# A change to a kernel

A Trainium2 kernel in raw Bass. Each change is traced through the code before it is run; then its result is given, and at the end why.

## The inputs

From the reference program:

~~~python
kernel_name = 'mk_audio_tower_d1_tok_audfeat256_r4_fd8a9b'
~~~

The reference program's inputs, by name, type and shape:

~~~text
x: float32 [4, 750, 64]
L0_tok_W_qry: float32 [64, 64]
L0_tok_W_key: float32 [64, 64]
L0_tok_v: float32 [64]
L0_tok_b: float32 [64]
L0_attn_ln1_g: float32 [64]
L0_attn_ln1_b: float32 [64]
L0_attn_qkv_w: float32 [64, 192]
L0_attn_qkv_b: float32 [192]
L0_attn_bias_table: float32 [1023]
L0_attn_scale: float32 []
L0_attn_proj_w: float32 [64, 64]
L0_attn_proj_b: float32 [64]
L0_attn_ln2_g: float32 [64]
L0_attn_ln2_b: float32 [64]
L0_ffn_gate_w: float32 [64, 8]
L0_ffn_gate_b: float32 [8]
L0_ffn_W1: float32 [8, 64, 128]
L0_ffn_b1: float32 [8, 128]
L0_ffn_W2: float32 [8, 128, 64]
L0_ffn_b2: float32 [8, 64]
~~~

## The kernel

This version passes the check below. Parts that the changes do not touch are left out, as marked.

~~~python
from contextlib import ExitStack
import concourse.bass as bass
from concourse import mybir
ALU = mybir.AluOpType
ACT = mybir.ActivationFunctionType
AX = mybir.AxisListType
F32 = mybir.dt.float32
F32R = mybir.dt.float32r
B, L, C = 4, 750, 64
WIN = 9
NW = L - WIN + 1
P = 14 * WIN
NT = -(-NW // P)
NP = NT * P
HALF = NP // 2
TAIL = WIN - 1
GROUPS = NP // WIN + 1
TW = GROUPS * WIN
QKW = 776
# ... lines 20 to 27 left out
MH = NW // 2
LEAD = 2 * NW - 2 - (TABLE - 1)
ZW = (NT - 1) * P + NW
# ... lines 31 to 36 stand in the diff
        return
    eng.wait_ge(sem, value)
def by_slot(*batches):
    slots = {}
    for b, parts in enumerate(batches):
        for part, slot in enumerate(parts):
            slots.setdefault(slot, []).append((b, part))
    return slots
def audio_tower(nc, xrow, xcol, w_qry, w_key, tok_v, tok_b, ln1_g, ln1_b, qkv_w, qkv_b, rtable, scale,
                proj_w, proj_b, ln2_g, ln2_b, gate_w, gate_b, w1, b1, w2, b2, out):
    with ExitStack() as ctx:
        def sb(name, shape, dt=F32):
            return ctx.enter_context(nc.sbuf_tensor(name, shape, dt))
        def sem(name):
            return ctx.enter_context(nc.semaphore(name))
        ps = ctx.enter_context(nc.psum_tensor("ps", [128, 8, 512], F32))
        table_ext = nc.dram_tensor("table_ext", (EXT,), F32)
        def f32(t):
            return t.bitcast(F32)
        ident = sb("ident", [128, 128])
# ... lines 57 to 76 left out
        projb = sb("projb", [P, 1, C])
# ... lines 78 to 90 left out
        xT = sb("xT", [128, 2, NP])
        qbuf, kbuf = sb("qbuf", [128, 2, QKW]), sb("kbuf", [128, 2, QKW])
        ts = sb("ts", [128, 2, RC, TW])
        th, tl = sb("th", [128, 2, RC, TW + 1], F32R), sb("tl", [128, 2, RC, TW + 1], F32R)
        frow = sb("frow", [4 * WIN, NP])
# ... lines 96 to 101 left out
        h0 = sb("h0", [P, B, NT, C])
        st = sb("st", [P, 2, 2 * NT, 6])
        ln = sb("ln", [P, 2, 8, 2 * NT])
# ... lines 105 to 117 stand in the diff
            .rearrange("p (b i c) -> p b i c", b=B, c=C)
        n3 = [n1[:, n % 2, :, :, :] for n in range(B)]
        pt = sb("pt", [P, 6, NT, E])
# ... lines 121 to 126 left out
        cwS = tl_f[0:P, 0:B * NP]
        qH = th_f[:, 0:B * NP].rearrange("p (b n) -> p b n", b=B)
        qL = [(tl_f if b < 2 else th_f)[:, (B + b % 2) * NP:(B + b % 2 + 1) * NP] for b in range(B)]
        RG, RW = 4, 8
        ge = kbuf.ap().rearrange("p j n -> p (j n)")[:, 0:RG * HALF].rearrange("p (k n) -> p k n", k=RG)
        gw = ts_f[:, 0:RW * HALF].rearrange("p (k n) -> p k n", k=RW)
        ysb = ts_f[:, RW * HALF:(RW + 2) * HALF].rearrange("p (k n) -> p k n", k=2)
        yo = h0
        x_in = [sem("x_in0"), sem("x_in1")]
        xrow_in, tokw_in, attw_in, ffnw_in = sem("xrow_in"), sem("tokw_in"), sem("attw_in"), sem("ffnw_in")
        ext_out, hankel_in, stored = sem("ext_out"), sem("hankel_in"), sem("stored")
        pad_set, blank_set, ident_set, const_set, edge_set, mask_step, b2_blank = (
            sem("pad_set"), sem("blank_set"), sem("ident_set"), sem("const_set"), sem("edge_set"),
            sem("mask_step"), sem("b2_blank"))
        prep_dve, prep_mm, prep_act, prep_pool = sem("prep_dve"), sem("prep_mm"), sem("prep_act"), sem("prep_pool")
        qk_mm, k_ev, q_ev = sem("qk_mm"), sem("k_ev"), sem("q_ev")
        sum_dve, sum_pool, tanh_h, tanh_f, tl_dve, f_mm = (
            sem("sum_dve"), sem("sum_pool"), sem("tanh_h"), sem("tanh_f"), sem("tl_dve"), sem("f_mm"))
        smax_chain, shifted, wexp, aw_done = sem("smax_chain"), sem("shifted"), sem("wexp"), sem("aw_done")
        f_copied, fT_mm, h0_off, s2_pow, s3_pow = (
            sem("f_copied"), sem("fT_mm"), sem("h0_off"), sem("s2_pow"), sem("s3_pow"))
        n3T_mm, lg_mm, lg_read, cwT_mm, b2_mm = sem("n3T_mm"), sem("lg_mm"), sem("lg_read"), sem("cwT_mm"), sem("b2_mm")
        tokv_in, tanh_w = sem("tokv_in"), sem("tanh_w")
        n1_even, n1_odd = sem("n1_even"), sem("n1_odd")
# ... lines 151 to 171 stand in the diff
        KC = 2 * B * E
        block = ctx.enter_context(nc.Block())
# ... lines 174 to 192 stand in the diff
        def cols(t):
            return t.rearrange("p (h n) -> p h n", h=2)
        @block.sync
        def _(sp):
# ... lines 197 to 201 left out
            for hf in range(2):
                rows = slice(C * hf, C * hf + C)
                sp.dma_start(wk2[rows, rows], w_key).then_inc(tokw_in, 16)
                sp.dma_start(wq2[rows, rows], w_qry).then_inc(tokw_in, 16)
            for hf in range(2):
                rows = slice(C * hf, C * hf + C)
# ... lines 208 to 210 left out
            for hf in range(2):
                rows = slice(C * hf, C * hf + C)
# ... lines 213 to 244 left out
            for b in range(B):
                sp.wait_ge(y_sum, 2 * (b + 1))
                sp.dma_start(out[b, 0:(NT - 1) * P, :].rearrange("(i p) c -> p i c", p=P),
                             yo[0:P, b, 0:NT - 1, :]).then_inc(stored, 16)
                sp.dma_start(out[b, (NT - 1) * P:NW, :], yo[0:NW - (NT - 1) * P, b, NT - 1, :]).then_inc(stored, 16)
            sp.wait_ge(stored, 32 * B)
# ... lines 251 to 258 left out
        def _(pool):
# ... lines 260 to 262 left out
            nc.gpsimd.memset(ident[:, :], 0.0).then_inc(mask_step, 1)
# ... lines 264 to 266 left out
            nc.gpsimd.affine_select(out=ident[:, :], in_=ident[:, :], compare_op=ALU.not_equal, fill=1.0, base=0,
                                    pattern=[[-1, 128]], channel_multiplier=1).then_inc(ident_set, 1)
# ... lines 269 to 297 left out
            for j in range(2):
# ... lines 299 to 302 left out
                nc.gpsimd.tensor_tensor(w[:, 6, :], w[:, 0, :], w[:, 5, :], ALU.mult).then_inc(ln1_pow, 1)
# ... lines 304 to 307 left out
            for half in (slice(0, E // 2), slice(E // 2, E)):
# ... lines 309 to 312 left out
            for b in range(B):
                nc.gpsimd.tensor_tensor(h0[:, b, :, :], h0[:, b, :, :], b2b[:, :, :].to_broadcast([P, NT, C]),
                                        ALU.add).then_inc(h0_off, 1)
            pool.wait_ge(h0_off, B)
            links = [0]
            def link(ins):
                links[0] += 1
                ins.then_inc(pool_chain, 1)
                pool.wait_ge(pool_chain, links[0])
            def post(b, part):
                def wide(t):
                    return t[:, :, :].to_broadcast([P, NT, C])
                def rows(t):
# ... lines 326 to 360 stand in the diff
                for b, part in POOL_POST.get(S0 + k, ()):
                    post(b, part)
        @block.vector
        def _(dve):
            nc.vector.memset(xT[:, :, L:NP], 0.0).then_inc(pad_set, 1)
# ... lines 366 to 370 left out
            for j in range(2):
                nc.vector.memset(qbuf[:, j, 0:4], 0.0)
                nc.vector.memset(qbuf[:, j, 4 + NP:QKW], 0.0)
                if j == 1:
                    nc.vector.memset(kbuf[:, j, NP:QKW], 0.0)
            nc.vector.memset(awE[:, :, :, :], 0.0)
            nc.vector.memset(kbuf[:, 0, NP:QKW], 0.0).then_inc(edge_set, 1)
# ... lines 378 to 383 left out
            nc.vector.tensor_copy(v_high, v2[:, :].unsqueeze(1).to_broadcast(nine)).then_inc(prep_dve, 1)
            dve.wait_ge(prep_dve, 1)
            nc.vector.tensor_tensor(v_low, v2[:, :].unsqueeze(1).to_broadcast(nine), f32(v_high),
                                    ALU.subtract).then_inc(prep_dve, 1)
            def queries(j):
                dve.wait_ge(qk_mm, j + 1)
                nc.vector.tensor_scalar(cols(qbuf[:, j, 4:4 + NP]), halves(6), tokb[:, 0:1], None,
                                        ALU.add).then_inc(q_ev, 1)
            def weights():
                dve.wait_ge(attw_in, ATTW)
                w = wqkv[:, 0:2 * C].rearrange("p (n c) -> p n c", n=2).unsqueeze(2).to_broadcast([128, 2, 2, C])
                nc.vector.tensor_scalar(wqk[:, :, :, :], w, gcol[:, 0:1], None, ALU.mult).then_inc(prep_dve, 1)
                dve.wait_ge(prep_dve, 3)
                flat_w = wqk[:, :, :, :].rearrange("p n d c -> p n (d c)")
                nc.vector.tensor_copy(wqk_h[:, :, :], flat_w).then_inc(prep_dve, 1)
                dve.wait_ge(prep_dve, 4)
                nc.vector.tensor_tensor(wqk_l[:, :, :], flat_w, f32(wqk_h[:, :, :]),
                                        ALU.subtract).then_inc(prep_dve, 1)
            def weights_out():
                dve.wait_ge(prep_mm, 3)
                dve.wait_ge(prep_act, 1)
                nc.vector.tensor_tensor(qkc[:, :], ps[:, 6, 0:2], qkb[:, :], ALU.add).then_inc(prep_dve, 1)
                nc.vector.tensor_tensor(tvc[:, :], ps[0:C, 6, 2:3], bvc[:, :], ALU.add).then_inc(prep_dve, 1)
            def values_folded():
                dve.wait_ge(prep_mm, 4)
                dve.wait_ge(ffnw_in, FFNW)
                nc.vector.tensor_scalar(wvp[:, :], ps[:, 6, 128:128 + C], gcol[:, 0:1], scalec[:, 0:1], ALU.mult,
                                        ALU.mult).then_inc(prep_dve, 1)
                dve.wait_ge(prep_dve, 8)
                nc.vector.tensor_copy(wvp_h[:, :], wvp[:, :]).then_inc(prep_dve, 1)
                dve.wait_ge(prep_dve, 9)
                nc.vector.tensor_tensor(wvp_l[:, :], wvp[:, :], f32(wvp_h[:, :]), ALU.subtract).then_inc(prep_dve, 1)
                nc.vector.scalar_tensor_tensor(out=projb[:, 0, :], in0=ps[0:P, 6, 256:256 + C],
                                               scalar=scalec[0:P, 0:1], in1=projb[:, 0, :], op0=ALU.mult,
                                               op1=ALU.add).then_inc(prep_dve, 1)
            def window_softmax(j):
# ... lines 420 to 428 left out
                nc.vector.tensor_tensor(es[:, j, :, :], es[:, j, :, :],
                                        mx[:, j, :].unsqueeze(2).to_broadcast([P, 2 * NT, WIN]),
                                        ALU.subtract).then_inc(shifted, 1)
            def window_weights(j):
# ... lines 433 to 443 left out
                nc.vector.tensor_reduce(mx[:, j, :], es[:, j, :, :], AX.X, ALU.add).then_inc(smax_chain, 1)
# ... lines 445 to 448 left out
            for k in range(KCH + 1):
# ... lines 450 to 459 left out
                if k == 0:
                    queries(1)
                    nc.vector.memset(pr[:, :, NW:NP], 0.0).then_inc(edge_set, 1)
                    weights()
                if k >= 1:
# ... lines 465 to 468 left out
                    nc.vector.tensor_tensor(tl[:, n, RP, 0:TW], ts[:, n, RP, :], f32(th[:, n, RP, 0:TW]),
                                            ALU.subtract).then_inc(tl_dve, 1)
# ... lines 471 to 499 left out
            def first_rows(j):
                for hf in range(2):
# ... lines 502 to 504 left out
                    r = rs[:, j, NT * hf:NT * hf + NT].unsqueeze(2).to_broadcast([P, NT, C])
                    nc.vector.tensor_tensor(h0[:, b, :, :], o, r, ALU.mult).then_inc(h0_out, 1)
# ... lines 507 to 512 left out
            def row_split(b):
                t = 4 + 2 * (b % 2)
                dve.wait_ge(hS_h, b + 1)
# ... lines 516 to 528 stand in the diff
                                               op0=ALU.add, op1=ALU.subtract).then_inc(kS_l, 1)
                dve.wait_ge(q_h, b + 1)
                nc.vector.scalar_tensor_tensor(out=cols(qL[b]), in0=halves(0), scalar=qkc[:, 0:1],
# ... lines 532 to 538 stand in the diff
                at_least(dve, hT_mm, b - 1)
                for i in range(NT):
                    ins = nc.vector.tensor_scalar(n1[:, 0, i, :, :], h0[:, b, i, :].unsqueeze(1).to_broadcast([P, 2, C]),
                                                  ln[:, j, 5, i:i + 1], ln[:, j, 6, i:i + 1], ALU.mult, ALU.add)
# ... lines 543 to 559 left out
            dve.wait_ge(prep_dve, 11)
            def scores(n):
                i = n % NT
                dve.wait_ge(s_mm, n + 1)
                at_least(dve, p_done, n - 1)
                bias = bass.AP(hankel, P * i + NW - 1, [[ZW, P], [-MH, 2], [-1, MH]])
                s = bass.AP(ps, 2 * (i % 2) * 512, [[8 * 512, P], [513, 2], [1, MH]])
# ... lines 567 to 591 stand in the diff
                    links[0] += 1
                    return ins.then_inc(post_dve, 1)
                def wide(t):
                    return t.unsqueeze(2).to_broadcast([P, NT, E])
                lg, eq, p, s1, s2 = (pt[:, n, :, :] for n in range(5))
                top, total, inv, first = (pm[:, n, :] for n in range(4))
                rk = rank[:, :].unsqueeze(1).to_broadcast([P, NT, E])
                def pick(step, src, sel):
                    if step == 0:
                        link(nc.vector.tensor_reduce(top, src, AX.X, ALU.max))
                    if step == 1:
                        link(nc.vector.tensor_tensor(eq, src, wide(top), ALU.is_equal))
                    if step == 2:
                        link(nc.vector.tensor_tensor(eq, eq, rk, ALU.mult))
                    if step == 3:
                        link(nc.vector.tensor_reduce(first, eq, AX.X, ALU.max))
                    if step == 4:
                        link(nc.vector.tensor_tensor(sel, eq, wide(first), ALU.is_equal))
# ... lines 610 to 616 stand in the diff
                elif part < 10:
                    if part == 5:
                        dve.wait_ge(h1_done, b + 1)
                    ins = row_moments(part - 5, link, h1[:, b, :, :], st3, ln3, 1.0 / C, EPS)
                    if part == 9:
                        ins.then_inc(var3, 1)
                elif part < 12:
                    h = part - 10
                    dve.wait_ge(nS_h, 2 * b + h + 1)
                    c = slice(HALF * h, HALF * h + HALF)
                    nc.vector.tensor_tensor(nS[C:128, b, c], ps[C:128, 7, 0:HALF], f32(nS[C:128, b, c]),
                                            ALU.subtract).then_inc(nS_l, 1)
                elif part == 12:
                    dve.wait_ge(lg_mm, b + 1)
                    nc.vector.tensor_tensor(lg, ps[0:P, 7, 0:NT * E].rearrange("p (i e) -> p i e", e=E),
                                            gateb[:, :, :].to_broadcast([P, NT, E]), ALU.add).then_inc(lg_read, 1)
                elif part == 13:
                    dve.wait_ge(lg_read, b + 1)
                    link(nc.vector.tensor_reduce(top, lg, AX.X, ALU.max))
                elif part == 14:
                    nc.vector.tensor_tensor(lg, lg, wide(top), ALU.subtract).then_inc(lg_shift, 1)
# ... lines 638 to 642 left out
                elif part == 17:
                    link(nc.vector.tensor_tensor(p, lg, wide(inv), ALU.mult))
                elif part < 23:
                    pick(part - 18, p, s1)
                elif part == 23:
                    link(nc.vector.scalar_tensor_tensor(out=lg, in0=s1, scalar=-2.0, in1=p, op0=ALU.mult, op1=ALU.add))
                elif part < 29:
                    pick(part - 24, lg, s2)
                elif part == 29:
                    link(nc.vector.tensor_tensor(s1, s1, s2, ALU.add))
                elif part == 30:
                    nc.vector.tensor_tensor(cws[:, 0:NT * E].rearrange("p (i e) -> p i e", e=E), s1, p,
                                            ALU.mult).then_inc(cw_done, 1)
                elif part < 33:
                    h = part - 31
                    dve.wait_ge(cw_h, 2 * b + h + 1)
                    c = slice(NP * b + HALF * h, NP * b + HALF * h + HALF)
                    nc.vector.tensor_tensor(cwS[LO:LO + E, c], ps[0:E, 7, 0:HALF], f32(cwS[0:E, c]),
                                            ALU.subtract).then_inc(cw_l, 1)
                else:
                    dve.wait_ge(b2_mm, b + 1)
                    nc.vector.tensor_tensor(h1[:, b, :, :], ps[0:P, 7, 0:NT * C].rearrange("p (i c) -> p i c", c=C),
                                            h1[:, b, :, :], ALU.add).then_inc(base_done, 1)
# ... lines 666 to 695 stand in the diff
                    dve.wait_ge(gelu_done, k + 1)
                    dve.wait_ge(cb_mm, k + 1)
                    at_least(dve, down_mm, k - RW + 1)
                    nc.vector.tensor_tensor(gw[:, k % RW, :], ge[:, k % RG, :], ps[:, 2 + k % 2, 0:HALF],
                                            ALU.mult).then_inc(gw_done, 1)
# ... lines 701 to 704 left out
        def y_up(act, n):
            act.wait_ge(down_mm, E * (n + 1))
            at_least(act, yT_mm, n - 1)
            nc.scalar.activation(ysb[:, n % 2, :], ps[:, 4 + n % 2, 0:HALF], ACT.Copy).then_inc(y_copied, 1)
        @block.scalar
        def _(act):
            def keys(j):
# ... lines 712 to 714 left out
                nc.scalar.activation(cols(kbuf[:, j, 0:NP]), halves(4), ACT.Copy).then_inc(k_ev, 1)
# ... lines 716 to 726 left out
            def scores_out(j):
                act.wait_ge(f_mm, (j + 1) * (WIN // RC))
                at_least(act, fT_mm, j)
                nc.scalar.activation(cols(frow[:, :]), halves(2 * j, 4 * WIN), ACT.Copy).then_inc(f_copied, 1)
            keys(0)
            for k in range(KCH):
# ... lines 733 to 735 left out
                if k == 1:
                    act.wait_ge(prep_mm, 3)
                    nc.scalar.activation(wvt[:, :], ps[0:C, 6, 64:64 + C], ACT.Copy).then_inc(prep_act, 1)
# ... lines 739 to 742 left out
            def weights_up(b):
                act.wait_ge(awT_mm, b + 1)
                at_least(act, tok_mm, b - 1)
                t, n = 6 - 4 * (b % 2), b % 2
                nc.scalar.activation(awT[:, n, :, :].rearrange("p (h i) n -> p h (i n)", h=2), halves(t, P), ACT.Copy)
                nc.scalar.activation(awE[0:TAIL, n, 0:4, EDGE:P], ps[0:TAIL, t, HALF:HALF + 4 * NE]
                                     .rearrange("p (i n) -> p i n", n=NE), ACT.Copy)
                nc.scalar.activation(awE[0:TAIL, n, 4, EDGE:P], ps[0:TAIL, t + 1, HALF:HALF + NE],
                                     ACT.Copy).then_inc(awT_ev, 1)
            def normalize(b):
                j, hf = b // 2, b % 2
                act.wait_ge(ln1_pow, 2 * j + 2)
                at_least(act, hT_mm, b - 1)
                for i in range(NT):
                    n = NT * hf + i
                    ins = nc.scalar.activation(n1[:, hf, i, :, :], h0[:, b, i, :].unsqueeze(1).to_broadcast([P, 2, C]),
                                               ACT.Identity, bias=ln[:, j, 6, n:n + 1], scale=ln[:, j, 5, n:n + 1])
                ins.then_inc(n1_odd, 1)
            def row_high(b):
                act.wait_ge(hT_mm, b + 1)
                nc.scalar.activation(cols(hS[:, b, :]), halves(4 + 2 * (b % 2)), ACT.Copy).then_inc(hS_h, 1)
            def high_parts(b):
                act.wait_ge(k_mm, b + 1)
# ... lines 766 to 774 stand in the diff
            weights_up(1)
            weights_up(2)
            weights_up(3)
            normalize(1)
            act.wait_ge(prep_dve, 11)
# ... lines 780 to 788 left out
            def probs(n):
                b, i = n // NT, n % NT
                act.wait_ge(s_max, n + 1)
                at_least(act, pT_mm, 2 * (n - 1))
                if i % 3 == 0:
# ... lines 794 to 806 stand in the diff
                    act.wait_ge(n3T_mm, 2 * b + h + 1)
                    nc.scalar.activation(nS[:, b, HALF * h:HALF * h + HALF], ps[:, 7, 0:HALF],
                                         ACT.Copy).then_inc(nS_h, 1)
                if part == 2:
                    act.wait_ge(lg_shift, b + 1)
                    nc.scalar.activation(pt[:, 0, :, :], pt[:, 0, :, :], ACT.Exp).then_inc(lg_exp, 1)
                if part in (3, 4):
                    h = part - 3
                    act.wait_ge(cwT_mm, 2 * b + h + 1)
                    if b == 0 and h == 0:
                        act.wait_ge(prep_pool, 6)
                    nc.scalar.activation(cwS[0:E, NP * b + HALF * h:NP * b + HALF * h + HALF], ps[0:E, 7, 0:HALF],
# ... lines 819 to 829 stand in the diff
                act.wait_ge(up_mm, k + 1)
                at_least(act, gw_done, k - RG + 1)
                nc.scalar.activation(ge[:, k % RG, :], ps[:, k % 2, 0:HALF], ACT.Gelu,
# ... lines 833 to 837 left out
        def _(pe):
            mm, tp = nc.tensor.matmul, nc.tensor.transpose
            def split_mm(o, pairs, start=True, stop=True):
                for n, (a, b) in enumerate(pairs):
                    ins = mm(o, a, b, start=start and n == 0, stop=stop and n == len(pairs) - 1)
                return ins
            def keys_queries(j):
# ... lines 845 to 848 left out
                for w, bank in ((wk2, 4), (wq2, 6)):
                    for h in range(2):
                        ins = mm(ps[:, bank + h, 0:HALF], w[:, :], xT[:, j, HALF * h:HALF * h + HALF],
                                 start=True, stop=True)
                ins.then_inc(qk_mm, 1)
            def weights():
                pe.wait_ge(attw_in, ATTW)
                pe.wait_ge(ident_set, 1)
# ... lines 857 to 863 left out
                tp(ps[0:C, 6, 64:64 + C], wqkv[0:C, 2 * C:3 * C], ident[0:C, 0:C]).then_inc(prep_mm, 1)
            def value_weights():
                pe.wait_ge(prep_act, 1)
                pe.wait_ge(prep_dve, 7)
# ... lines 868 to 871 left out
            def window_scores(k):
                j, q = k // (WIN // RC), k % (WIN // RC)
                if k == 0:
                    pe.wait_ge(prep_dve, 2)
# ... lines 876 to 900 left out
            def window_up(b):
                j, hf = b // 2, b % 2
                pe.wait_ge(aw_done, b + 1)
                if b == 0:
                    pe.wait_ge(prep_dve, 11)
# ... lines 906 to 911 left out
                for i in range(NT - 1):
                    o = ps[0:TAIL, t + i // 4, HALF + NE * (i % 4):HALF + NE * (i % 4) + NE]
                    ins = tp(o, aw[EDGE:P, NT * hf + i, P:P + TAIL], ident[EDGE:P, EDGE:P])
                ins.then_inc(awT_mm, 1)
            def window_out(b):
# ... lines 917 to 920 left out
                if b == 0:
                    pe.wait_ge(xrow_in, 2 * B * 16)
# ... lines 923 to 926 left out
                for i in range(NT):
                    last = i == NT - 1
                    ins = mm(ps[0:P, b % 2, C * i:C * i + C], awT[:, hf, i, :], xr[0:P, j, i, hf, :], start=True,
                             stop=last)
                    if not last:
                        ins = mm(ps[0:P, b % 2, C * i:C * i + C], awE[:, hf, i, :], xr[0:P, j, i + 1, hf, :],
# ... lines 933 to 939 stand in the diff
                    pe.wait_ge(awT_ev, 3)
                stay_warm(4 + 2 * (b % 2), (10, 0, 3, 3)[b])
                pe.wait_ge(n1_odd if b % 2 else n1_even, b // 2 + 1)
                for i in range(NT):
                    ins = tp(ps[:, 4 + 2 * (b % 2) + i // 3, P * (i % 3):P * (i % 3) + P],
                             n1[:, b % 2, i, :, :].rearrange("p d c -> p (d c)"), ident[0:P, 0:P])
                ins.then_inc(hT_mm, 1)
            def project(b):
                at_least(pe, kS_l, b)
                if b == 0:
                    pe.wait_ge(awT_ev, B)
                    stay_warm(2, 5)
                pe.wait_ge(hS_h, b + 1)
                pe.wait_ge(hS_l, b + 1)
                for n, bank, done in ((1, 2, k_mm), (0, 0, q_mm)):
                    if n == 0:
                        at_least(pe, q_l, b)
                        if b == 0:
                            pe.wait_ge(h0_out, B)
                    for h in range(2):
                        x = hS[:, b, HALF * h:HALF * h + HALF]
# ... lines 961 to 965 left out
                ins.then_inc(v_mm, 1)
# ... lines 967 to 989 left out
            for b in range(B):
                project(b)
                if b + 2 < B:
                    rows_up(b + 2)
# ... lines 994 to 1000 stand in the diff
                for h in range(2):
                    keys = kS[:, b, (MH - 1) * h:(MH - 1) * h + MH + 1]
                    ins = split_mm(ps[0:P, 2 * (i % 2) + h, 0:MH + 1],
                                   [(qH[:, b, P * i:P * i + P], keys), (qL[b][:, P * i:P * i + P], keys)])
                ins.then_inc(s_mm, 1)
            def probs_up(n):
                i = n
                if n == 0:
                    stay_warm(4, 6)
# ... lines 1010 to 1033 stand in the diff
                    c, s = last_post[-1]
                    pe.wait_ge(*((nS_l, 2 * c + s + 1), (nS_l, 2 * c + s + 1), (lg_read, c + 1), (cw_l, 2 * c + s - 2),
                                 (cw_l, 2 * c + s - 2), (base_done, c + 1))[s])
                last_post.append((b, step))
                if step < 2:
                    pe.wait_ge(n3_done, b + 1)
                    for i in range(3):
                        ins = tp(ps[:, 7, P * i:P * i + P],
                                 n3[b][:, 3 * step + i, :, :].rearrange("p d c -> p (d c)"), ident[0:P, 0:P])
                    ins.then_inc(n3T_mm, 1)
                elif step == 2:
                    pe.wait_ge(nS_l, 2 * b + 2)
                    if b == 0:
                        pe.wait_ge(prep_pool, 6)
                    for i in range(NT):
                        y = nS[:, b, P * i:P * i + P]
                        ins = split_mm(ps[0:P, 7, E * i:E * i + E], [(y, gate_h[:, :]), (y, gate_l[:, :])])
                    ins.then_inc(lg_mm, 1)
                elif step < 5:
                    pe.wait_ge(cw_done, b + 1)
                    for i in range(3):
                        c0 = E * (3 * (step - 3) + i)
                        ins = tp(ps[0:TALL, 7, P * i:P * i + P], cws[:, c0:c0 + TALL], ident[0:P, 0:P])
                    ins.then_inc(cwT_mm, 1)
                else:
                    pe.wait_ge(cw_l, 2 * b + 2)
                    for i in range(NT):
                        c = cwS[:, NP * b + P * i:NP * b + P * i + P]
                        ins = split_mm(ps[0:P, 7, C * i:C * i + C], [(c, b2_h[:, :]), (c, b2_l[:, :])])
                    ins.then_inc(b2_mm, 1)
            scores(0)
            scores(1)
            for n in range(B * NT):
                probs_up(n)
                if n + 2 < B * NT:
# ... lines 1069 to 1075 stand in the diff
                n, e = k // E, k % E
                b, hf = n // 2, n % 2
                x = nS[:, b, HALF * hf:HALF * hf + HALF]
                at_least(pe, gelu_done, k - 1)
                split_mm(ps[:, k % 2, 0:HALF], [(w1_h[:, e, :], x), (w1_l[:, e, :], x)]).then_inc(up_mm, 1)
                at_least(pe, gw_done, k - 1)
                mm(ps[:, 2 + k % 2, 0:HALF], picker[:, e, :], cwS[:, HALF * n:HALF * n + HALF],
                   start=True, stop=True).then_inc(cb_mm, 1)
            def down(k):
                n, e = k // E, k % E
                pe.wait_ge(gw_done, k + 1)
                if e == 0:
                    at_least(pe, y_copied, n - 1)
                side = C * (e % 2)
                mm(ps[side:side + C, 4 + n % 2, 0:HALF], w2s[:, e, :], gw[:, k % RW, :],
                   start=(e < 2), stop=(e >= E - 2)).then_inc(down_mm, 1)
            def y_rows(n):
# ... lines 1093 to 1101 stand in the diff
                    pe.wait_ge(cw_l, k // E + 2)
                if k == E:
# ... lines 1104 to 1109 stand in the diff
                    for m in range(k - LAG, k - LAG + TURN):
                        down(m)
                if k % E == 7 and k > E and k < KC:
# ... lines 1113 to 1118 left out
def kernel(**inputs):
# ... lines 1120 to 1124 left out
    for name in _INS:
        a = _np.asarray(inputs['x' if name == 'x_columns' else name])
        if name == 'x_columns':
            a = a.transpose(0, 2, 1).reshape(B // 2, 2 * C, L)
# ... lines 1129 to 1141 left out
~~~

## The check

Each version is built for the chip and then run in the instruction-level simulator with its race detector on. The run must end, and the outputs must be finite and agree with the reference within bounds. A version can fail by a data race, a semaphore race, a deadlock, NaN or inf, wrong values, a read of memory that it has not written, or a refusal by the build. The simulator fills memory that was never written with NaN and refuses most reads of bytes that still belong to an earlier tile.

## Change 1, to the kernel above

~~~diff
--- before.py
+++ after.py
@@ -31,6 +31,8 @@
 GROUPS_T = P // WIN + 1
 EXT = ZW + P
 TALL = 72
+GT = 3
+NG = B * NT // GT
 CWS = (NT - 1) * E + TALL
 def at_least(eng, sem, value):
     if isinstance(value, int) and value <= 0:
@@ -105,13 +107,15 @@
         n1 = sb("n1", [P, 2, NT, 2, C])
         hS = sb("hS", [128, B, NP], F32R)
         kS = sb("kS", [128, B, NP], F32R)
-        v_hl = sb("v_hl", [P, B, NT, 2, C], F32R)
+        vals = sb("vals", [P, B, NT, C])
         sc = sb("sc", [P, 2, NW])
         nmax = sb("nmax", [P, 2])
         pr = xT[0:P, :, :]
         rsum, rinv = sb("rsum", [P, NT]), sb("rinv", [P, NT])
-        pT_h, pT_l = sb("pT_h", [P, 2, NP], F32R), sb("pT_l", [P, 2, NP], F32R)
-        ob, ol = (qbuf[0:P, n, 0:2 * NT * C].rearrange("p (b i c) -> p b i c", b=2, i=NT) for n in range(2))
+        pT = sb("pT", [P, 2, NT, GT, P])
+        oT = sb("oT", [128, GT * P])
+        fold = sb("fold", [128, C])
+        ob = qbuf[0:P, 0, 0:2 * NT * C].rearrange("p (b i c) -> p b i c", b=2, i=NT)
         st2, st3 = sb("st2", [P, NT, 6]), sb("st3", [P, NT, 6])
         ln2, ln3 = sb("ln2", [P, 8, NT]), sb("ln3", [P, 8, NT])
         h1 = xr[0:P, :, :, :, :].rearrange("p j i h c -> p (j i h c)")\
@@ -151,21 +155,22 @@
         awT_mm, awT_ev, tok_mm, ln1_chain, h0_out, ln1_var, ln1_pow = (
             sem("awT_mm"), sem("awT_ev"), sem("tok_mm"), sem("ln1_chain"), sem("h0_out"), sem("ln1_var"),
             sem("ln1_pow"))
-        hT_mm, hS_h, hS_l, k_mm, kS_h, kS_l, v_mm, v_h, v_l = (
+        hT_mm, hS_h, hS_l, k_mm, kS_h, kS_l, v_mm, v_ev = (
             sem("hT_mm"), sem("hS_h"), sem("hS_l"), sem("k_mm"), sem("kS_h"), sem("kS_l"), sem("v_mm"),
-            sem("v_h"), sem("v_l"))
+            sem("v_ev"))
         q_mm, q_h, q_l, s_mm, s_max, p_done = (sem("q_mm"), sem("q_h"), sem("q_l"), sem("s_mm"),
                                                sem("s_max"), sem("p_done"))
-        pT_mm, pT_hi, pT_lo, pv_mm = sem("pT_mm"), sem("pT_hi"), sem("pT_lo"), sem("pv_mm")
-        rinv_done, o_read, o_bias, var2, h1_done, var3, n3_done = (
-            sem("rinv_done"), sem("o_read"), sem("o_bias"), sem("var2"), sem("h1_done"), sem("var3"),
+        pT_mm, pT_ev, pv_mm, oT_ev, o_mm, fold_set = (sem("pT_mm"), sem("pT_ev"), sem("pv_mm"), sem("oT_ev"),
+                                                      sem("o_mm"), sem("fold_set"))
+        rinv_done, o_read, var2, h1_done, var3, n3_done = (
+            sem("rinv_done"), sem("o_read"), sem("var2"), sem("h1_done"), sem("var3"),
             sem("n3_done"))
         pool_chain, post_dve, nS_h, nS_l, lg_shift, lg_exp, cw_done, cw_h, cw_l, base_done = (
             sem("pool_chain"), sem("post_dve"), sem("nS_h"), sem("nS_l"), sem("lg_shift"),
             sem("lg_exp"), sem("cw_done"), sem("cw_h"), sem("cw_l"), sem("base_done"))
         up_mm, cb_mm, gelu_done, gw_done, down_mm = (
             sem("up_mm"), sem("cb_mm"), sem("gelu_done"), sem("gw_done"), sem("down_mm"))
-        y_copied, yT_mm, y_add, y_sum = sem("y_copied"), sem("yT_mm"), sem("y_add"), sem("y_sum")
+        y_copied, yT_mm, y_sum = sem("y_copied"), sem("yT_mm"), sem("y_sum")
         TOKW, ATTW, FFNW = 4 * 16, 12 * 16, 13 * 16
         REST = L - (NT - 1) * P
         KCH = 2 * (WIN // RC)
@@ -174,19 +179,18 @@
         S0 = B * NT
         def x(*slots):
             return tuple(S0 + n for n in slots)
-        PE_POST = by_slot((13.5, 14.5, 15.5, 20.5, 21.5, 23), (19, 20, 21) + x(5, 7, 9), x(11, 13, 15, 27, 29, 36),
-                          x(26, 31, 33, 44, 46, 49))
-        ACT_POST = by_slot((14, 15, 17, 21, 22), (19, 20, 22) + x(6, 8), x(12, 14, 18, 28, 30),
-                           x(27, 32, 36, 45, 47))
-        DVE_POST = by_slot((7, 8, 8, 8, 8, 11, 11, 11, 11, 11, 15, 16, 17, 17, 17) + (18,) * 5 + (19,) * 5 + (20,) * 6
-                           + (22, 23, S0 + 1),
-                           (13, 14, 14, 14, 14, 16, 17, 17, 17, 17, 20, 21, 22, 22, 22) + (23,) * 4
-                           + x(0) * 3 + x(1) * 3 + x(2) * 3 + x(3) * 3 + x(6, 8, 10),
-                           (19, 20, 20, 20, 20, 23) + x(0, 0, 0, 0, 12, 14, 16, 16, 17)
-                           + x(*(n for n in range(18, 26) for _ in range(2))) + x(28, 30, 37),
-                           x(8, 9, 9, 10, 10, 18, 19, 19, 20, 20, 27, 32, 34, 34, 35)
-                           + x(*(n for n in range(36, 44) for _ in range(2))) + x(45, 47, 50))
-        POOL_POST = by_slot((), (), (0, 0, 0, 0) + x(0, 0, 0), x(5, 9, 11, 13, 20, 21, 22))
+        PE_POST = by_slot((16.5, 17.5, 18.5, 22.5, 23) + x(1), x(3, 5, 7, 13, 14, 17), x(18, 20, 22, 28, 30, 34),
+                          x(36, 38, 40, 46, 47, 50))
+        ACT_POST = by_slot((17, 18, 19, 23, 23), x(4, 6, 9, 14, 15), x(19, 21, 24, 29, 31), x(37, 39, 42, 47, 48))
+        DVE_POST = by_slot((9,) + (10,) * 4 + (13,) + (14,) * 4 + (17, 18, 19, 19, 19) + (20,) * 5 + (21,) * 5
+                           + (22,) * 6 + (23,) + x(0, 2),
+                           (15,) + (16,) * 4 + (19,) + (20,) * 4 + x(4, 6, 8, 8, 8) + x(9) * 3 + x(10) * 5
+                           + x(11) * 5 + x(12) * 3 + x(14, 15, 18),
+                           (22,) + (23,) * 4 + x(3) + x(4) * 4 + x(19, 21, 23, 23, 23) + x(24) * 4 + x(25) * 4
+                           + x(26) * 4 + x(27) * 4 + x(29, 31, 35),
+                           x(5, 6, 6, 7, 7, 14, 15, 15, 16, 16, 37, 39, 41, 41, 41) + x(42) * 4 + x(43) * 4
+                           + x(44) * 4 + x(45) * 4 + x(47, 48, 51))
+        POOL_POST = by_slot((), (), (0, 0, 0) + x(0, 0, 0), x(8, 9, 10, 17, 18, 19))
         assert all(sum(p[0] == b for ps in DVE_POST.values() for p in ps) == 34 for b in range(B))
         def halves(bank, rows=128):
             return ps[0:rows, bank:bank + 2, 0:HALF]
@@ -326,35 +330,30 @@
                     return t.unsqueeze(2).to_broadcast([P, NT, C])
                 o = ob[:, b % 2, :, :]
                 if part == 0:
-                    pool.wait_ge(o_read, 2 * b + 2)
-                    link(nc.gpsimd.tensor_tensor(o, o, ol[:, b % 2, :, :], ALU.add))
-                    nc.gpsimd.tensor_tensor(o, o, wide(projb), ALU.add).then_inc(o_bias, 1)
-                if part == 1:
                     pool.wait_ge(var2, b + 1)
                     link(nc.gpsimd.tensor_tensor(ln2[:, 5, :], ln2[:, 4, :], half_neg[:, 0:NT], ALU.pow))
                     nc.gpsimd.tensor_tensor(ln2[:, 6, :], ln2[:, 0, :], ln2[:, 5, :], ALU.mult).then_inc(s2_pow, 1)
-                if part == 2:
+                if part == 1:
                     pool.wait_ge(s2_pow, b + 1)
                     link(nc.gpsimd.tensor_tensor(o, o, rows(ln2[:, 5, :]), ALU.mult))
                     link(nc.gpsimd.tensor_tensor(o, o, rows(ln2[:, 6, :]), ALU.add))
-                if part == 3:
+                if part == 2:
                     link(nc.gpsimd.tensor_tensor(o, o, wide(g2b), ALU.mult))
                     nc.gpsimd.tensor_tensor(h1[:, b, :, :], o, h0[:, b, :, :], ALU.add).then_inc(h1_done, 1)
-                if part == 4:
+                if part == 3:
                     pool.wait_ge(var3, b + 1)
                     link(nc.gpsimd.tensor_tensor(ln3[:, 5, :], ln3[:, 4, :], half_neg[:, 0:NT], ALU.pow))
                     nc.gpsimd.tensor_tensor(ln3[:, 6, :], ln3[:, 0, :], ln3[:, 5, :], ALU.mult).then_inc(s3_pow, 1)
-                if part == 5:
+                if part == 4:
                     pool.wait_ge(s3_pow, b + 1)
                     link(nc.gpsimd.tensor_tensor(o, h1[:, b, :, :], rows(ln3[:, 5, :]), ALU.mult))
-                if part == 6:
+                if part == 5:
                     at_least(pool, n3T_mm, 2 * (b - 1))
                     twice = [P, NT, 2, C]
                     nc.gpsimd.tensor_tensor(n3[b], o.unsqueeze(2).to_broadcast(twice),
                                             ln3[:, 6, :].unsqueeze(2).unsqueeze(3).to_broadcast(twice),
                                             ALU.add).then_inc(n3_done, 1)
-            for b, parts in ((0, (0, 1, 2, 3)), (1, (0,)), (0, (4, 5, 6)), (1, (1, 2, 3)), (2, (0,)),
-                             (1, (4, 5, 6)), (2, (1, 2, 3))):
+            for b, parts in ((0, (0, 1, 2)), (0, (3, 4, 5)), (1, (0, 1, 2)), (1, (3, 4, 5)), (2, (0, 1, 2))):
                 for part in parts:
                     post(b, part)
             for k in range(KC):
@@ -516,13 +515,17 @@
                 nc.vector.tensor_tensor(cols(hS[C:128, b, :]), ps[C:128, t:t + 2, 0:HALF], cols(f32(hS[C:128, b, :])),
                                         ALU.subtract).then_inc(hS_l, 1)
             def first_splits(b):
-                def values_low():
-                    dve.wait_ge(v_h, b + 1)
+                def values_biased():
+                    dve.wait_ge(v_mm, b + 1)
                     v = ps[0:P, 4 + 2 * (b % 2), 0:NT * C].rearrange("p (i c) -> p i c", c=C)
-                    nc.vector.tensor_tensor(v_hl[:, b, :, 1, :], v, f32(v_hl[:, b, :, 0, :]),
-                                            ALU.subtract).then_inc(v_l, 1)
+                    nc.vector.tensor_tensor(vals[:, b, :, :], v, projb[:, :, :].to_broadcast([P, NT, C]),
+                                            ALU.add).then_inc(v_ev, 1)
+                if b == 0:
+                    dve.wait_ge(prep_dve, 11)
+                    dve.wait_ge(ident_set, 1)
+                    nc.vector.tensor_tensor(fold[:, :], ident[:, 0:C], ident[:, C:2 * C], ALU.add).then_inc(fold_set, 1)
                 if b < B - 2:
-                    values_low()
+                    values_biased()
                 dve.wait_ge(kS_h, b + 1)
                 nc.vector.scalar_tensor_tensor(out=cols(kS[C:128, b, :]), in0=ps[C:128, 2:4, 0:HALF],
                                                scalar=qkc[C:128, 1:2], in1=cols(f32(kS[C:128, b, :])),
@@ -532,7 +535,7 @@
                                                in1=cols(f32(qH[:, b, :])), op0=ALU.add,
                                                op1=ALU.subtract).then_inc(q_l, 1)
                 if b >= B - 2:
-                    values_low()
+                    values_biased()
             def normalize(b):
                 j = b // 2
                 dve.wait_ge(ln1_pow, 2 * j + 2)
@@ -567,25 +570,19 @@
                 nc.vector.tensor_tensor_reduce(
                     out=sc[:, i % 2, :].rearrange("p (h m) -> p h m", h=2), in0=s, in1=bias, scale=-1.0, scalar=BIG,
                     op0=ALU.add, op1=ALU.min, accum_out=nmax[:, i % 2:i % 2 + 1]).then_inc(s_max, 1)
-            def probs_low(n, h):
-                i = n
-                at_least(dve, pv_mm, n - 1)
-                dve.wait_ge(pT_hi, 2 * n + h + 1)
-                c = slice(HALF * h, HALF * h + HALF)
-                nc.vector.tensor_tensor(pT_l[:, i % 2, c], ps[0:P, 4 + h, 0:HALF], f32(pT_h[:, i % 2, c]),
-                                        ALU.subtract).then_inc(pT_lo, 1)
-            def attention_out(n):
-                b, g = n // 2, n % 2
-                tiles = slice(3 * g, 3 * g + 3)
-                dve.wait_ge(p_done, 3 * n + 3)
+            def weight_sums(g):
+                tiles = slice(GT * (g % 2), GT * (g % 2) + GT)
+                dve.wait_ge(p_done, GT * g + GT)
                 nc.vector.reciprocal(rinv[:, tiles], rsum[:, tiles]).then_inc(rinv_done, 1)
-                dve.wait_ge(rinv_done, n + 1)
-                dve.wait_ge(pv_mm, 3 * n + 3)
+            def attention_out(g):
+                b = g // 2
+                tiles = slice(GT * (g % 2), GT * (g % 2) + GT)
+                dve.wait_ge(rinv_done, g + 1)
+                dve.wait_ge(o_mm, g + 1)
                 at_least(dve, n3_done, b - 1)
-                o = ps[0:P, 6, 0:3 * 2 * C].rearrange("p (i l c) -> p i l c", l=2, c=C)
-                r = rinv[:, tiles].unsqueeze(2).to_broadcast([P, 3, C])
-                nc.vector.tensor_tensor(ob[:, b % 2, tiles, :], o[:, :, 0, :], r, ALU.mult)
-                nc.vector.tensor_tensor(ol[:, b % 2, tiles, :], o[:, :, 1, :], r, ALU.mult).then_inc(o_read, 1)
+                o = ps[0:P, 6, 0:GT * C].rearrange("p (i c) -> p i c", c=C)
+                r = rinv[:, tiles].unsqueeze(2).to_broadcast([P, GT, C])
+                nc.vector.tensor_tensor(ob[:, b % 2, tiles, :], o, r, ALU.mult).then_inc(o_read, 1)
             links = [0]
             def post(b, part):
                 def link(ins):
@@ -610,7 +607,7 @@
                 at_least(dve, post_dve, links[0])
                 if part < 5:
                     if part == 0:
-                        dve.wait_ge(o_bias, b + 1)
+                        dve.wait_ge(o_read, 2 * b + 2)
                     ins = row_moments(part, link, ob[:, b % 2, :, :], st2, ln2, 1.0 / C, EPS)
                     if part == 4:
                         ins.then_inc(var2, 1)
@@ -666,30 +663,25 @@
             scores(0)
             scores(1)
             for n in range(B * NT):
-                if n >= 3 and n % 3 == 0:
-                    attention_out(n // 3 - 1)
-                parts = DVE_POST.get(n, ())
-                late = 2 if len(parts) > 3 and parts[-1][1] >= 15 else 0
-                for b, part in parts[:len(parts) - late]:
-                    post(b, part)
-                probs_low(n, 0)
-                for b, part in parts[len(parts) - late:][:1]:
-                    post(b, part)
-                probs_low(n, 1)
-                for b, part in parts[len(parts) - late:][1:]:
-                    post(b, part)
+                if n >= GT and n % GT == 0:
+                    weight_sums(n // GT - 1)
+                if n >= 2 * GT and n % GT == 0:
+                    attention_out(n // GT - 2)
                 if n + 2 < B * NT:
                     scores(n + 2)
-            attention_out(2 * B - 1)
+                for b, part in DVE_POST.get(n, ()):
+                    post(b, part)
+            weight_sums(NG - 1)
+            attention_out(NG - 2)
             def y_down(n):
                 b, hf = n // 2, n % 2
                 tiles = slice(3 * hf, 3 * hf + 3)
                 dve.wait_ge(yT_mm, n + 1)
-                y = ps[0:P, 6, 0:3 * 128].rearrange("p (t l c) -> p t l c", l=2, c=C)
-                nc.vector.tensor_tensor(yo[:, b, tiles, :], y[:, :, 0, :], h1[:, b, tiles, :], ALU.add).then_inc(y_add, 1)
-                dve.wait_ge(y_add, n + 1)
-                nc.vector.tensor_tensor(yo[:, b, tiles, :], y[:, :, 1, :], yo[:, b, tiles, :], ALU.add).then_inc(y_sum, 1)
+                y = ps[0:P, 6, 0:3 * C].rearrange("p (t c) -> p t c", c=C)
+                nc.vector.tensor_tensor(yo[:, b, tiles, :], y, h1[:, b, tiles, :], ALU.add).then_inc(y_sum, 1)
             for k in range(KC + 1):
+                if k == 2:
+                    attention_out(NG - 1)
                 for b, part in DVE_POST.get(S0 + k, ()):
                     post(b, part)
                 if k < KC:
@@ -766,9 +758,6 @@
                 nc.scalar.activation(cols(kS[:, b, :]), halves(2), ACT.Identity, bias=qkc[:, 1:2]).then_inc(kS_h, 1)
                 act.wait_ge(q_mm, b + 1)
                 nc.scalar.activation(cols(qH[:, b, :]), halves(0), ACT.Identity, bias=qkc[:, 0:1]).then_inc(q_h, 1)
-                act.wait_ge(v_mm, b + 1)
-                nc.scalar.activation(v_hl[:, b, :, 0, :], ps[0:P, 4 + 2 * (b % 2), 0:NT * C]
-                                     .rearrange("p (i c) -> p i c", c=C), ACT.Copy).then_inc(v_h, 1)
             weights_up(0)
             scores_out(1)
             window_exp(1)
@@ -794,13 +783,18 @@
                     at_least(act, rinv_done, 2 * (b - 1) + i // 3 + 1)
                 nc.scalar.activation(pr[:, i % 2, 0:NW], sc[:, i % 2, :], ACT.Exp, bias=nmax[:, i % 2:i % 2 + 1],
                                      scale=-1.0, accum_out=rsum[:, i:i + 1]).then_inc(p_done, 1)
-            def probs_high(n):
-                i = n
-                at_least(act, pv_mm, n - 1)
+            def probs_out(n):
+                g, t = n // GT, n % GT
+                at_least(act, pv_mm, g - 1)
                 for h in range(2):
                     act.wait_ge(pT_mm, 2 * n + h + 1)
-                    nc.scalar.activation(pT_h[:, i % 2, HALF * h:HALF * h + HALF], ps[0:P, 4 + h, 0:HALF],
-                                         ACT.Copy).then_inc(pT_hi, 1)
+                    nc.scalar.activation(pT[:, g % 2, 3 * h:3 * h + 3, t, :],
+                                         ps[0:P, 4 + h, 0:HALF].rearrange("p (m n) -> p m n", n=P),
+                                         ACT.Copy).then_inc(pT_ev, 1)
+            def sums_out(g):
+                act.wait_ge(pv_mm, g + 1)
+                at_least(act, o_mm, g)
+                nc.scalar.activation(oT[:, :], ps[:, 6, 0:GT * P], ACT.Copy).then_inc(oT_ev, 1)
             def post(b, part):
                 if part < 2:
                     h = part
@@ -819,11 +813,14 @@
                                          ACT.Copy).then_inc(cw_h, 1)
             probs(0)
             for n in range(B * NT):
-                probs_high(n)
+                probs_out(n)
+                if n % GT == 1 and n > GT:
+                    sums_out(n // GT - 1)
                 if n + 1 < B * NT:
                     probs(n + 1)
                 for b, part in ACT_POST.get(n, ()):
                     post(b, part)
+            sums_out(NG - 1)
             for k in range(KC):
                 for b, part in ACT_POST.get(S0 + k, ()):
                     post(b, part)
@@ -933,7 +930,7 @@
                                  start=False, stop=True)
                 ins.then_inc(tok_mm, 1)
             def rows_up(b):
-                at_least(pe, v_l, b - 1)
+                at_least(pe, v_ev, b - 1)
                 if b == 0:
                     pe.wait_ge(shifted, 2)
                 if b == 1:
@@ -994,7 +991,7 @@
             stay_warm(5, 6)
             pe.wait_ge(kS_l, B)
             pe.wait_ge(q_l, B)
-            pe.wait_ge(v_l, B)
+            pe.wait_ge(v_ev, B)
             def scores(n):
                 b, i = n // NT, n % NT
                 at_least(pe, s_max, n - 1)
@@ -1010,24 +1007,28 @@
                 pe.wait_ge(p_done, n + 1)
                 if n == 0:
                     pe.wait_ge(edge_set, 2)
-                at_least(pe, pT_lo, 2 * n)
+                at_least(pe, pT_ev, 2 * n)
                 for m in range(NT):
                     ins = tp(ps[0:P, 4 + m // 3, P * (m % 3):P * (m % 3) + P], pr[:, i % 2, P * m:P * m + P],
                              ident[0:P, 0:P])
                     if m % 3 == 2:
                         ins.then_inc(pT_mm, 1)
-            def values(n):
-                b, i = n // NT, n % NT
-                if i % 3 == 0:
-                    at_least(pe, o_read, n // 3)
-                o = ps[0:P, 6, 2 * C * (i % 3):2 * C * (i % 3) + 2 * C]
-                for part, (pT, ready) in enumerate(((pT_h, pT_hi), (pT_l, pT_lo))):
-                    for m in range(NT):
-                        if m % 3 == 0:
-                            pe.wait_ge(ready, 2 * n + m // 3 + 1)
-                        ins = mm(o, pT[:, i % 2, P * m:P * m + P], v_hl[:, b, m, :, :].rearrange("p l c -> p (l c)"),
-                                 start=(part == 0 and m == 0), stop=(part == 1 and m == NT - 1))
+            def values(g):
+                b = g // 2
+                pe.wait_ge(pT_ev, 2 * GT * (g + 1))
+                at_least(pe, o_read, g)
+                for m in range(NT):
+                    side = C * (m % 2)
+                    ins = mm(ps[side:side + C, 6, 0:GT * P], vals[:, b, m, :],
+                             pT[:, g % 2, m, :, :].rearrange("p t n -> p (t n)"), start=(m < 2), stop=(m >= NT - 2))
                 ins.then_inc(pv_mm, 1)
+            def values_rows(g):
+                pe.wait_ge(oT_ev, g + 1)
+                if g == 0:
+                    pe.wait_ge(fold_set, 1)
+                for t in range(GT):
+                    ins = mm(ps[0:P, 6, C * t:C * t + C], oT[:, P * t:P * t + P], fold[:, :], start=True, stop=True)
+                ins.then_inc(o_mm, 1)
             last_post = []
             def post(b, step):
                 if last_post:
@@ -1069,7 +1070,10 @@
                     scores(n + 2)
                 for b, step in PE_POST.get(n - 0.5, ()):
                     post(b, step)
-                values(n)
+                if n % GT == 0 and n > 0:
+                    values(n // GT - 1)
+                if n % GT == 2 and n > GT:
+                    values_rows(n // GT - 1)
                 for b, step in PE_POST.get(n, ()):
                     post(b, step)
             def up(k):
@@ -1093,9 +1097,11 @@
                 pe.wait_ge(y_copied, n + 1)
                 at_least(pe, y_sum, n)
                 for t in range(3):
-                    ins = tp(ps[0:P, 6, 128 * t:128 * t + 128], ysb[:, n % 2, P * t:P * t + P], ident[:, :])
+                    ins = mm(ps[0:P, 6, C * t:C * t + C], ysb[:, n % 2, P * t:P * t + P], fold[:, :], start=True,
+                             stop=True)
                 ins.then_inc(yT_mm, 1)
             pe.wait_ge(s_max, B * NT)
+            values(NG - 1)
             LAG, TURN = 6, 4
             for k in range(KC + LAG):
                 if k % (2 * E) == 0 and k < KC:
@@ -1104,6 +1110,8 @@
                     pe.wait_ge(o_read, 2 * B)
                 if k < KC:
                     up(k)
+                if k == 1:
+                    values_rows(NG - 1)
                 for b, step in PE_POST.get(S0 + k, ()):
                     post(b, step)
                 if k >= LAG and (k - LAG) % TURN == 0:
~~~

### Trace

1. Hunks in order.
 - Constants GT = 3 and NG = 8.
 - SBUF: v_hl, pT_h, pT_l and ol go; vals, pT, oT and fold come; ob stays in qbuf plane 0.
 - Semaphores: v_ev, pT_ev, oT_ev, o_mm and fold_set come; v_h, v_l, pT_hi, pT_lo, o_bias and y_add go.
 - All four slot tables change.
 - Pool post is renumbered 0..5 and the bias add is gone.
 - DVE: values_biased and fold in first_splits; probs_low gone; weight_sums and attention_out split; y_down is one add.
 - ACT: v copy gone; probs_out and sums_out new.
 - PE: values per group of three tiles in bank 6, values_rows folds into bank 6, y_rows uses fold.

2. Shapes. NW = 742, P = 126, NT = 6, NP = 756, HALF = 378. `mm(ps[side:side+C, 6, 0:GT * P], vals[:, b, m, :], pT[...])` has K = 126, M = 64 and N = 378, which is 1512 B and fits one bank. Both operands are F32. side is 0 or 64. `start=(m < 2)` starts m=0 in quadrants 0-1 and m=1 in quadrants 2-3. The Trainium skill's PSUM page makes the cleared region the bank times the quadrants written, so m=1 does not clear m=0's bits, and m=2..5 accumulate.

3. Is the fold algebra right? fold[p,c] = ident[p,c] + ident[p,64+c], which is 1 at p=c and p=64+c. `mm(..., oT[:, P*t:...], fold)` gives out[q,c] = oT[c,q] + oT[64+c,q], the sum of even and odd m. All 128 rows of oT are written by the copy of bank 6, and both sides were written by m=0 and m=1. ysb works likewise: down writes both sides for e<2.

4. Is the bias still applied? values_biased adds projb to every v row, and the result is divided by rsum. The same probabilities weigh v and projb, and pr columns 742..755 are zero (edge_set 2 is waited), so exactly projb appears once. `dve.wait_ge(prep_dve, 11)` covers the write of projb: two in the v split, 3-5 weights, 6-7, 8-10, then 11.

5. fold is read by PE after `fold_set, 1`; DVE builds it after ident_set 1. vals is read after `pe.wait_ge(v_ev, B)`. rows_up(b) waits v_ev b-1, so bank 4+2*(b%2) has been read for b-2. The ACT reader of the values in that bank is gone with v_h.

6. pT. probs_out(n) writes `pT[:, g % 2, 3h:3h+3, t, :]`, 3 by 126 from ps bank 4+h. values(g) waits pT_ev 6(g+1): g=0 needs 6, which is n=0..2. Reuse: `at_least(act, pv_mm, g - 1)`; group 2 (n=6) waits pv_mm 1. Banks 4 and 5: probs_up(n) waits pT_ev 2n. The first down into bank 4 follows values(7), which waited 48.

7. Bank 6 cycle, g=0. values(0) at PE n=3; sums_out(0) at ACT n=4 waits pv_mm 1; values_rows(0) at PE n=5 waits oT_ev 1; attention_out(0) at DVE n=6 waits o_mm 1; values(1) at PE n=6 waits o_read 1. ACT n=4 then issues probs(5), which needs s_max 6 from DVE iteration 3. PE scores(8) needs s_max 7 from iteration 4. No loop closes. oT reuse is held by `at_least(act, o_mm, g)`. Every pair of accesses to bank 6 is ordered.

8. Counts. values 0..6 at n=3..21, 7 after. sums_out 0..6 at 4..22, 7 after. values_rows 0..6 at 5..23, 7 at k=1. attention_out 0..5 at 6..21, 6 after, 7 at k=2. weight_sums 0..6 at 3..21, 7 after. probs(21) needs rinv_done 6, from DVE n=18. rinv tiles of g are rewritten at n=9 for g=2, after attention_out(0) at 6.

9. The handover. PE at 23: probs_up, step 3 (cw_done 1 from DVE 22), values_rows(6), step 4, which waits cw_l 1. DVE part 31 at 23 waits cw_h 1, ACT part 3 at 23, which waits cwT_mm 1 from step 3. This closes. values(7) waits o_read 7: DVE after its loop. PE k=0 waits cw_l 2: DVE part 32 at S0 after cw_h 2 from ACT at 23. PE k=1 values_rows(7) waits oT_ev 8, issued before ACT's k loop. DVE k=2 attention_out(7) sees o_mm 8. No deadlock.

10. DVE table totals against the assert. Batch 0: 1+4+1+4+5+5+5+6+1+2 = 34. Batch 1: 5+5+5+3+5+5+3+3 = 34. Batch 2: 5+5+5+16+3 = 34. Batch 3: 5+5+5+16+3 = 34.

11. Post order per batch. Batch 0: PE step 0 at n=17, ACT 17, DVE 17; step 1 at n=18 waits nS_l 1; step 2 at 19 waits nS_l 2; DVE 12-14 at 19, ACT exp at 19, part 15 at 20. Batch 1: S3 waits base_done 1 (DVE S2), S4, S5, S6, S7, S8, exp S9, cw_done S12, PE S13, S14 with cw_l 3 from DVE S14 through ACT S14, then S15, S17, S18. Batch 2 step 0 at S18 waits base_done 2 from DVE S18, which needs b2_mm 2 from S17. Batch 2: 20, 22, 28, 30, 34 with DVE 35. Batch 3: 36, 38, 40, 46, 47 (cw_l 7 from ACT/DVE 47), 50, 51. Expert loops need cw_l 4 at k=32, 6 at 64 and 8 at 96 (E=16, as the counts suggest), met at S15, S31 and S48.

12. Part 0 of DVE now waits `o_read, 2 * b + 2`: b=0 at 9 follows attention_out(1); b=1 at 15 follows 3; b=2 at 22 follows 5; b=3 at S5 follows 7. ob reuse: attention_out(4) waits n3_done 1 and 6 waits n3_done 2. Pool order is b0, b1, then b2 parts 0-2, all fed by var2 and var3 at DVE 10, 14, 16, 20, 23.

13. Are the single ln2 and ln3 overwritten early? ln2 for batch b+1 comes after part 5 of b waited h1_done: 13<15, 19<22, S3<S5. ln3 of batch 2 (S3, S4) follows the n3_done 2 wait at k=2. ln3 of batch 3 (S14-S16) comes before DVE part 10 of batch 2 (S19), so nS_h does not protect it. Part 5 of batch 3 waits h1_done 4, incremented by a Pool instruction later than batch 2's n3 write. The Trainium skill's GPSIMD page says each core begins the next instruction only after its own share, and completion needs all eight cores, so h1_done 4 implies the ln3 reads ended. That closes.

14. n3 slots: batch 2 waits n3T_mm 2 and batch 3 waits 4, met at n=18 and S5.

15. y_down: `y_sum` increments once per n, and SP's 2*(b+1) still matches. y_rows(0) comes at k=23, after o_read 8 at k=E.

16. Space: 24384 B go (12288 + 12096) and 26056 B come (6144 + 18144 + 1512 + 256), so +1672 B. Lines of allocations are left out, so the total cannot be formed.

17. Weighing: no wait lacks its producer and the numbers agree. The riskiest access is DVE's rewrite of ln3 for batch 3, closed by `dve.wait_ge(h1_done, b + 1)`. The remaining doubt is unseen allocations. A pass is forecast.

Verdict before the run: it passes the check (chance of passing: 84 in 100).

### Result

The version passed the check. It also gave the right result on a Trainium2 chip.

## Why change 1 passed

A near version deadlocked:

~~~text
DeadlockException: Deadlock detected!
simulate(): machine quiescent with 9 timeline(s) still parked — deadlock:
  Core 0: DVE waits for ACT, ACT waits for PE, PE waits for DVE.
  Core 0: DVE is stuck at I-771 (TensorTensor, kernel.py:658): cw_h (Sem187) is 0 and must be >= 1. ACT I-1601 (Activation, kernel.py:813) would add 1, but comes 3 instructions after I-1597, where ACT is stuck; 7 more instructions would add to it.
  Core 0: ACT is stuck at I-1597 (EventSemaphore, just before kernel.py:798): pv_mm (Sem170) is 7 and must be >= 8. PE I-2694 (Matmult, kernel.py:1023) would add 1, but comes 27 instructions after I-2663, where PE is stuck.
[cut]
~~~

From that version to this one:

~~~diff
--- before.py
+++ after.py
@@ -180,17 +180,16 @@
         def x(*slots):
             return tuple(S0 + n for n in slots)
-        PE_POST = by_slot((16.5, 17.5, 18.5, 22.5, 23, 23), (22, 23) + x(2, 8, 10, 12), x(11, 13, 15, 27, 29, 36),
-                          x(26, 31, 33, 44, 46, 49))
-        ACT_POST = by_slot((17, 18, 19) + x(0, 0), (23,) + x(0, 3, 9, 11), x(12, 14, 18, 28, 30),
-                           x(27, 32, 36, 45, 47))
+        PE_POST = by_slot((16.5, 17.5, 18.5, 22.5, 23) + x(1), x(3, 5, 7, 13, 14, 17), x(18, 20, 22, 28, 30, 34),
+                          x(36, 38, 40, 46, 47, 50))
+        ACT_POST = by_slot((17, 18, 19, 23, 23), x(4, 6, 9, 14, 15), x(19, 21, 24, 29, 31), x(37, 39, 42, 47, 48))
         DVE_POST = by_slot((9,) + (10,) * 4 + (13,) + (14,) * 4 + (17, 18, 19, 19, 19) + (20,) * 5 + (21,) * 5
-                           + (22,) * 6 + x(0, 0, 3),
-                           (15,) + (16,) * 4 + (19,) + (20,) * 4 + (23,) + x(0, 3, 3, 3) + x(4) * 3 + x(5) * 4
-                           + x(6) * 4 + x(7) * 4 + x(8, 9, 11, 13),
-                           (22,) + (23,) * 4 + x(4) + x(5) * 4 + x(12, 14, 16, 16, 17)
-                           + x(*(n for n in range(18, 26) for _ in range(2))) + x(28, 30, 37),
-                           x(8, 9, 9, 10, 10, 18, 19, 19, 20, 20, 27, 32, 34, 34, 35)
-                           + x(*(n for n in range(36, 44) for _ in range(2))) + x(45, 47, 50))
-        POOL_POST = by_slot((), (), (0, 0, 0) + x(0, 0, 0), x(9, 11, 13, 20, 21, 22))
+                           + (22,) * 6 + (23,) + x(0, 2),
+                           (15,) + (16,) * 4 + (19,) + (20,) * 4 + x(4, 6, 8, 8, 8) + x(9) * 3 + x(10) * 5
+                           + x(11) * 5 + x(12) * 3 + x(14, 15, 18),
+                           (22,) + (23,) * 4 + x(3) + x(4) * 4 + x(19, 21, 23, 23, 23) + x(24) * 4 + x(25) * 4
+                           + x(26) * 4 + x(27) * 4 + x(29, 31, 35),
+                           x(5, 6, 6, 7, 7, 14, 15, 15, 16, 16, 37, 39, 41, 41, 41) + x(42) * 4 + x(43) * 4
+                           + x(44) * 4 + x(45) * 4 + x(47, 48, 51))
+        POOL_POST = by_slot((), (), (0, 0, 0) + x(0, 0, 0), x(8, 9, 10, 17, 18, 19))
         assert all(sum(p[0] == b for ps in DVE_POST.values() for p in ps) == 34 for b in range(B))
         def halves(bank, rows=128):
~~~

The weak point is the handover from the tile loop to the expert loop. PE issues `values(NG - 1)` only after its tile loop, and ACT issues `sums_out(NG - 1)`, which waits `pv_mm` 8, before any S0 slot. So nothing PE waits for inside its loop may come from an S0 slot of ACT.

PE step 4 of batch 0 sits at slot 23 and first waits `cw_l` 1. DVE part 31 adds that after `cw_h` 1, which ACT part 3 adds. In the near version `ACT_POST` had `(17, 18, 19) + x(0, 0)`, so part 3 stood behind `sums_out(7)`. The message shows the ring: DVE lacks `cw_h` 1, ACT I-1597 lacks `pv_mm` 8, and the Matmult adding it is 27 instructions past PE's stop. PE's wait is not named. It is likely step 4's `cw_l` 1: from there to the last matmul of `values(7)` the near version's slots give 24 transposes and matmuls (3 of step 4, 12 of step 5, 3 of batch 1 step 1, 6 of `values(7)`), and waits that stand as instructions of their own can make up the rest of the 27.

Here `(17, 18, 19, 23, 23)` puts ACT parts 3 and 4 before `sums_out(7)`. DVE part 31 is at 23, and PE step 5 moves to `x(1)`, past `values(7)`. The deciding rule, in-order issue per engine, is in the code and the message.

The trace in hindsight. Step 9 decided it: it placed DVE part 31 and ACT part 3 at 23, ahead of `sums_out(7)`.

Step 11 is false in "4 at k=32, 6 at 64 and 8 at 96 (E=16". The value of E is in no printed line, but `L0_ffn_W1: float32 [8, 64, 128]` points to E = 8, and `k % E == 7` fits that. The waits then fall at k = 16, 32 and 48, still met by S15, S31 and S48, the last in the same slot.

Step 15 is false in "y_rows(0) comes at k=23": with E = 8 the first k meeting the printed condition is 15. Both rested on a guess about left-out lines.

The result settles step 16's doubt: the allocations fit.

To carry over. When slot tables move work across the end of a software-pipelined loop, take each wait inside the loop and follow its producers on the other engines. None may sit behind a drain step that waits for work the first engine issues only after its loop.
